# A change to a kernel

A Trainium2 kernel in raw Bass. Each change is traced through the code before it is run; then its result is given, and at the end why.

## The kernel

This version passes the check below. Lines that stand in the diff are not repeated here, as marked.

~~~python
from contextlib import ExitStack
import concourse.bass as bass
from concourse import mybir
F32 = mybir.dt.float32
F32R = mybir.dt.float32r
BF16 = mybir.dt.bfloat16
I32 = mybir.dt.int32
U32 = mybir.dt.uint32
ALU = mybir.AluOpType
ACT = mybir.ActivationFunctionType
P = 128
LOG_P = 7
QUAD = 32
GROUP = P // QUAD
TILES = 2
# ... lines 16 to 21 stand in the diff
    return [0] + [1 + f for f in range(nemb) if f not in TABLED] + [1 + f for f in TABLED]
def dlrm_tower(nc, dense, ids, tables, w1, w2, b2, w3, out):
    B = dense.shape[0]
    NEMB = len(tables)
    NF = NEMB + 1
    order = feature_order(NEMB)
    NT = len(TABLED)
    NG = NF - NT
    H1, H2 = w1.shape[2], w2.shape[1]
    PASSES = B // (P * TILES)
    NS = P * TILES
    TG = -(-NG // FPB)
    UNITS = P // (GROUP * UNIT)
    SHIFTS = (NF - 1) // 2
    ZC = 3
    ZR = NF * SHIFTS // ZC
    C1, O1, O2 = ZC + 1, H1 // P, H2 // P
    QS = NS // GROUP
    GT = P // GROUP
    TC = STAGE // P
    ROWS = [tables[f].shape[0] for f in TABLED]
# ... lines 43 to 67 stand in the diff
        def psum(name, shape):
            return ctx.enter_context(nc.psum_tensor(name, shape, F32))
        def sem(name):
            return ctx.enter_context(nc.semaphore(name))
        idx = sb("idx", [P, TILES, NEMB], I32)
        emb = sb("emb", [P, TILES, NG, P])
        xt = sb("xt", [P, TILES, P, QUAD])
# ... lines 75 to 84 stand in the diff
        zs_lo = sb("zs_lo", [P, C1, NS], F32R)
        w1_hi = sb("w1_hi", [P, C1, H1], F32R)
        w1_lo = sb("w1_lo", [P, C1, H1], F32R)
        w2_hi = sb("w2_hi", [P, O1, H2], F32R)
        w2_lo = sb("w2_lo", [P, O1, H2], F32R)
        w3s = sb("w3s", [P, O2])
        b2s = sb("b2s", [P, O2])
# ... lines 92 to 116 stand in the diff
        ids_loaded = sem("ids_loaded")
        halves_step = sem("halves_step")
        ids_turned_full = sem("ids_turned_full")
        ids_turned_taken = sem("ids_turned_taken")
        xt_padded = sem("xt_padded")
        bias_step = sem("bias_step")
        idx_ready = [sem(f"idx_ready{k}") for k in range(TILES)]
        dense_ready = [sem(f"dense_ready{k}") for k in range(TILES)]
        tile_opened = sem("tile_opened")
        gathered = [[sem(f"gathered{k}_{g}") for g in range(TG)] for k in range(TILES)]
        ring_full = sem("ring_full")
        ring_taken = sem("ring_taken")
        idb_opened = sem("idb_opened")
        idb_full = sem("idb_full")
        onehot_made = sem("onehot_made")
        z_full = [sem(f"z_full{e}") for e in range(2)]
        z_taken = [sem(f"z_taken{e}") for e in range(2)]
# ... lines 134 to 146 stand in the diff
            cuts = sorted({0, NF} | {c * ZR - at for c in range(ZC) if 0 < c * ZR - at < NF})
            READ += [(shift, a, b, (at + a) % ZR, (at + a) // ZR) for a, b in zip(cuts, cuts[1:])]
        READS = len(READ)
        def i_is(i, n):
            return isinstance(i, int) and i == n
        def turned(g):
            return range(g * FPB, min(NG, (g + 1) * FPB))
# ... lines 154 to 160 stand in the diff
            def load_tile(i, k):
                t = TILES * i + k
                sp.dma_start(idx[:, k, :], ids_t[bass.ds(t, 1), :, :].rearrange("a p f -> p (a f)")
                             ).then_inc(idx_ready[k], 16)
                sp.dma_start(emb[:, k, 0, :], dense_t[bass.ds(t, 1), :, :].rearrange("a p d -> p (a d)")
                             ).then_inc(dense_ready[k], 16)
# ... lines 167 to 193 stand in the diff
                    sp.sem_inc(sp_passed, 1)
                if not (isinstance(i, int) and i == 0):
                    sp.wait_ge(bounce_read, 16 * READS * i)
                    sp.sem_inc(sp_passed, 1)
                rows = bounce.rearrange("j n m s -> (j n) m s")
                sp.dma_start(rows[:, 0:NF, :], zb[:]).then_inc(bounce_written, 16)
                sp.dma_start(rows[:, NF:NF + SHIFTS, :], zb[:, 0:SHIFTS, :]).then_inc(bounce_written, 16)
            def bounce_in(i):
                sp.wait_ge(bounce_written, 32 * i + 32)
                sp.sem_inc(sp_passed, 1)
                if isinstance(i, int) and i == 0:
                    sp.wait_ge(bias_step, 1)
                else:
                    sp.wait_ge(zs_lo_made, i)
                flat = bounce.rearrange("j n m s -> j (n m s)")
                step = (NF + SHIFTS + 1) * QS
                for shift, n0, n1, row, chunk in READ:
                    diagonal = flat[:, shift * QS:shift * QS + NF * step].rearrange("j (n x) -> n j x", x=step)
                    sp.dma_start(zs[row:row + n1 - n0, chunk, :].rearrange("n (j s) -> n j s", s=QS),
                                 diagonal[n0:n1, :, 0:QS]).then_inc(bounce_read, 16)
            def next_tile(i, k):
                sp.wait_ge(ring_full, fill_number(i, ("turn", k, TG - 1)) + 1)
                sp.sem_inc(sp_passed, 1)
                load_tile(i + 1, k)
            def one_pass(i):
                bounce_out(i - 1)
                next_tile(i, 0)
                bounce_in(i - 1)
                next_tile(i, 1)
            next_tile(0, 0)
            next_tile(0, 1)
            one_pass(1)
            with sp.Fori(LAG, PASSES - 1) as i:
                one_pass(i)
            for i in (PASSES - 2, PASSES - 1):
                bounce_out(i)
                bounce_in(i)
            sp.wait_ge(bounce_read, 16 * READS * PASSES)
# ... lines 232 to 238 stand in the diff
            if kind == "w2":
                return [w[:, :, :].rearrange("p c o -> p (c o)") for w in (w2_hi, w2_lo)]
            return [w[:, x:x + WPC, :].rearrange("p c o -> p (c o)") for w in (w1_hi, w1_lo)]
        @block.gpsimd
        def _(pool):
            def gather_tile(i, k):
                pool.wait_ge(idx_ready[k], 16 * i + 16)
                pool.sem_inc(tile_opened, 1)
                for g in range(TG):
                    for x in turned(g):
                        if x == 0:
                            continue
                        f = order[x] - 1
                        pool.indirect_dma_start(
                            emb[:, k, x, :], None, tables[f],
                            bass.IndirectOffsetOnAxis(ap=idx[:, k, f:f + 1].bitcast(U32), axis=0),
                        ).then_inc(gathered[k][g], 16)
            nc.gpsimd.memset(ident[:], 0.0).then_inc(consts_zero, 1)
            nc.gpsimd.memset(pick[:], 0.0).then_inc(consts_zero, 1)
            nc.gpsimd.iota(row_of_int[:], pattern=[[P, TC]], base=0, channel_multiplier=1).then_inc(consts_made, 1)
            pool.wait_ge(consts_zero, 2)
# ... lines 260 to 270 stand in the diff
                    gather_tile(i, k)
        def take_z(eng, copy, e, i, k, u):
            if k == 0 and u == e and not (isinstance(i, int) and i == 0):
                eng.wait_ge(bounce_written, 32 * i)
            eng.wait_ge(z_full[e], ZU * i + (k * UNITS + u) // 2 + 1)
            s0 = k * GT + u * UNIT
            for j in range(GROUP):
                last = copy(zb[QUAD * j:QUAD * (j + 1), :, s0:s0 + UNIT],
                            zps[e][QUAD * j:QUAD * (j + 1), :, j * NF:(j + 1) * NF].rearrange("p g m -> p m g"))
            last.then_inc(z_taken[e], 1)
        @block.vector
# ... lines 282 to 293 stand in the diff
            def split_h1(i, x):
                n = 2 * (i - LAG) + x + 1
                dve.wait_ge(h1_hi_made, n)
                nc.vector.scalar_tensor_tensor(
# ... lines 298 to 330 stand in the diff
                                        ALU.logical_shift_right).then_inc(halves_step, 1)
                nc.vector.tensor_scalar(halves_int[:, :, NT + n], ids_all[:, :, f], P - 1, None,
                                        ALU.bitwise_and).then_inc(halves_step, 1)
            dve.wait_ge(halves_step, 2 * NT)
            nc.vector.tensor_copy(halves, halves_int).then_inc(halves_step, 1)
            dve.wait_ge(consts_made, 3)
            nc.vector.tensor_copy(row_of[:], row_of_int[:]).then_inc(halves_step, 1)
# ... lines 338 to 347 stand in the diff
            with dve.Fori(LAG, PASSES - 1) as i:
                one_pass(i, mlp=True, last=False)
            one_pass(PASSES - 1, mlp=True, last=True)
            for x in range(2):
                split_h1(PASSES, x)
            split_zs(PASSES)
            for x in range(2):
                split_h1(PASSES + 1, x)
        @block.scalar
        def _(act):
            def take_turn(i, k, g):
# ... lines 359 to 372 stand in the diff
                act.wait_ge(ring_full, fill_number(i, what) + 1)
                nc.scalar.activation(h1_hi[:, 2 * x:2 * x + 2, :].rearrange("p o s -> p (o s)"),
                                     ring[bank(i, what)][:], ACT.Relu).then_inc(h1_hi_made, 1)
                act.wait_ge(h1_lo_made, 2 * (i - LAG) + x + 1)
                act.sem_inc(ring_taken, 1)
# ... lines 378 to 383 stand in the diff
                last.then_inc(ring_taken, 1)
            def take_l3(i):
# ... lines 386 to 405 stand in the diff
                elif what[0] == "l2":
# ... lines 407 to 435 stand in the diff
                nc.scalar.copy(ids_turned[:, e * w:(e + 1) * w], zps[e][0:2 * NT, :, :].rearrange("p t s -> p (t s)")
                               ).then_inc(ids_turned_taken, 1)
# ... lines 438 to 454 stand in the diff
                n = fill_number(i, what)
                if not isinstance(n, int) or n >= RING:
                    pe.wait_ge(ring_taken, n - RING + 1)
                return ring[bank(i, what)]
            def turn(i, k, g):
                ps = open_bank(i, ("turn", k, g))
                n = len([x for x in turned(g) if x > 0])
                pe.wait_ge(gathered[k][g], 16 * n * i + 16 * n)
                if g == 0:
                    pe.wait_ge(dense_ready[k], 16 * i + 16)
                for x, f in enumerate(turned(g)):
                    last = nc.tensor.transpose(ps[:, x * P:(x + 1) * P], emb[:, k, f, :], ident[:])
                last.then_inc(ring_full, 1)
            def broadcast_ids(i, pair):
                done = NT * i + 2 * pair
                if not isinstance(done, int) or done > 0:
# ... lines 471 to 477 stand in the diff
                ps = open_bank(i, ("look", t))
                pe.wait_ge(onehot_made, NT * i + t + 1)
# ... lines 480 to 486 stand in the diff
                e, nth = u % 2, (k * UNITS + u) // 2
                if not (isinstance(i, int) and i == 0 and nth == 0):
                    pe.wait_ge(z_taken[e], ZU * i + nth)
# ... lines 490 to 497 stand in the diff
                nc.tensor.matmul(ps, w_hi, x_hi, start=first, stop=False)
                nc.tensor.matmul(ps, w_hi, x_lo, start=False, stop=False)
                return nc.tensor.matmul(ps, w_lo, x_hi, start=False, stop=last_one)
            def layer1(i, x):
                ps = open_bank(i, ("l1", x))
                pe.wait_ge(zs_lo_made, i - LAG + 1)
                for o in range(2 * x, 2 * x + 2):
                    for c in range(C1):
                        kk = ZR + 1 if c == 0 else ZR if c < ZC else P
                        cols = slice(o * P, (o + 1) * P)
                        last = split_product(ps[:, (o % 2) * NS:(o % 2 + 1) * NS], w1_hi[0:kk, c, cols],
                                             w1_lo[0:kk, c, cols], zs_hi[0:kk, c, :], zs_lo[0:kk, c, :],
                                             c == 0, c == C1 - 1)
                last.then_inc(ring_full, 1)
            def layer2(i):
                ps = open_bank(i, ("l2",))
                pe.wait_ge(h1_lo_made, 2 * (i - LAG) + 2)
                for o in range(O2):
                    for c in range(O1):
                        cols = slice(o * P, (o + 1) * P)
                        last = split_product(ps[:, o * NS:(o + 1) * NS], w2_hi[:, c, cols], w2_lo[:, c, cols],
                                             h1_hi[:, c, :], h1_lo[:, c, :], c == 0, c == O1 - 1)
                last.then_inc(ring_full, 1)
            def layer3(i):
                ps = open_bank(i, ("l3",))
                pe.wait_ge(ring_taken, fill_number(i, ("l2",)) + 1)
                for c in range(O2):
                    last = nc.tensor.matmul(ps[0:1, 0:NS], w3s[:, c:c + 1], h2[:, c, :],
                                            start=(c == 0), stop=(c == O2 - 1))
                last.then_inc(ring_full, 1)
            def layer(i, what):
                if what[0] == "l1":
                    layer1(i, what[1])
                elif what[0] == "l2":
                    layer2(i)
# ... lines 533 to 561 stand in the diff
                one_pass(i, mlp=True, last=False)
            one_pass(PASSES - 1, mlp=True, last=True)
            for i in (PASSES, PASSES + 1):
                for what in LAST:
                    layer(i, what)
def kernel(**inputs):
# ... lines 568 to 574 stand in the diff
        return nc.dram_tensor(name, arrays[name].shape, mybir.dt.from_np(arrays[name].dtype),
                              kind="ExternalInput").ap()
    ids = inputs["ids"]
    n = ids.shape[1] + 1
    order = feature_order(n - 1)
    w1 = np.asarray(inputs["W_top1"])
    pairs = n * (n - 1) // 2
    chunks = 3
    per = pairs // chunks
    w1_chunks = np.zeros((P, chunks + 1, w1.shape[1]), w1.dtype)
    for row in range(pairs):
        shift, a = row // n + 1, row % n
        b = (a + shift) % n
        lo, hi = min(order[a], order[b]), max(order[a], order[b])
        w1_chunks[row % per, row // per] = w1[lo * n - lo * (lo + 1) // 2 + hi - lo - 1]
    w1_chunks[per, 0] = np.asarray(inputs["b_top1"])
    w1_chunks[:, chunks] = w1[pairs:]
    args = dict(
        dense=dram("dense", inputs["r_dense"]), ids=dram("ids", ids),
        tables=[dram(f"tbl_{f}", inputs[f"tbl_{f}"]) for f in range(n - 1)],
        w1=dram("w1", w1_chunks),
        w2=dram("w2", inputs["W_top2"]),
        b2=dram("b2", np.asarray(inputs["b_top2"]).reshape(-1, P).T),
        w3=dram("w3", np.asarray(inputs["W_top3"]).reshape(-1, P).T),
    )
    out = nc.dram_tensor("scores", (ids.shape[0], 1), F32, kind="ExternalOutput").ap()
    dlrm_tower(nc, out=out, **args)
    r = run_bass_kernel_spmd(nc, [arrays], core_ids=[0])
    return r.results[0]["scores"]
~~~

## The check

Each version is built for the chip and then run in the instruction-level simulator with its race detector on. The run must end, and the outputs must be finite and agree with the reference within bounds. A version can fail by a data race, a semaphore race, a deadlock, NaN or inf, wrong values, a read of memory that it has not written, or a refusal by the build. The simulator fills memory that was never written with NaN and refuses most reads of bytes that still belong to an earlier tile.

## Change 1, to the kernel above

~~~diff
--- before.py
+++ after.py
@@ -16,6 +16,7 @@
 FPB = 4
 UNIT = 8
 RING = 3
+BUFS = 4
 STAGE = 8 * P
 TABLED = [6, 7, 8, 9, 20, 21, 22]
 def feature_order(nemb):
@@ -43,25 +44,30 @@
     ids_t = ids.rearrange("(t p) f -> t p f", p=P)
     dense_t = dense.rearrange("(t p) d -> t p d", p=P)
     out_row = out.rearrange("b a -> a b")
-    MLP = {1: ("l1", 0), 3: ("l1", 1), 4: ("l2",), 5: ("l3",)}
+    LAST = [("l1", 0), ("l1", 1), ("l2",), ("l3",)]
     LAG = 2
-    def fills(mlp):
-        o = [("turn", 0, g) for g in range(TG)]
-        for t in range(NT):
-            o += [("look", t)] + ([MLP[t]] if mlp and t in MLP else [])
-        return o + [("turn", 1, g) for g in range(TG)]
-    FIRST, STEADY, LAST = fills(False), fills(True), list(MLP.values())
-    assert len(STEADY) % RING == 0
+    TURN0, TURN1 = ([("turn", k, g) for g in range(TG)] for k in range(TILES))
+    LOOKS = [("look", t) for t in range(NT)]
+    FILLS = {
+        "first": LOOKS + TURN0 + TURN1,
+        "second": TURN0 + LOOKS + TURN1,
+        "steady": TURN0 + LOOKS[:BUFS] + LAST[0:1] + LOOKS[BUFS:] + TURN1 + LAST[1:],
+        "last": TURN0 + LOOKS[:BUFS] + LAST[0:1] + LOOKS[BUFS:] + LAST[1:] + TURN1,
+    }
+    assert len(FILLS["steady"]) % RING == 0
+    def kind_of(i):
+        return {0: "first", 1: "second", PASSES - 1: "last"}.get(i, "steady") if isinstance(i, int) else "steady"
     def fill_number(i, what):
         if isinstance(i, int) and i < LAG:
-            return len(FIRST) * i + FIRST.index(what)
+            return len(FILLS["first"]) * i + FILLS[kind_of(i)].index(what)
+        before = len(FILLS["first"]) * LAG
         if isinstance(i, int) and i >= PASSES:
-            return len(FIRST) * LAG + len(STEADY) * (PASSES - LAG) + len(LAST) * (i - PASSES) + LAST.index(what)
-        return (i - LAG) * len(STEADY) + len(FIRST) * LAG + STEADY.index(what)
+            return before + len(FILLS["steady"]) * (PASSES - LAG) + len(LAST) * (i - PASSES) + LAST.index(what)
+        return (i - LAG) * len(FILLS["steady"]) + before + FILLS[kind_of(i)].index(what)
     def bank(i, what):
         if isinstance(i, int):
             return fill_number(i, what) % RING
-        return (len(FIRST) * LAG + STEADY.index(what)) % RING
+        return (len(FILLS["first"]) * LAG + FILLS["steady"].index(what)) % RING
     with ExitStack() as ctx:
         def sb(name, shape, dt=F32):
             return ctx.enter_context(nc.sbuf_tensor(name, shape, dt))
@@ -75,10 +81,10 @@
         ident = sb("ident", [P, P])
         row_of_int = sb("row_of_int", [P, TC], I32)
         row_of = sb("row_of", [P, TC])
-        pick = sb("pick", [2 * NT, NT, P], BF16)
+        pick = sb("pick", [2 * NT, NT], BF16)
         ids_turned = sb("ids_turned", [2 * NT, B], BF16)
         table = sb("table", [P, NT, 2, TC, P], F32R)
-        onehot = sb("onehot", [P, 2, TC, NS], F32R)
+        onehot = sb("onehot", [P, BUFS, TC, NS], F32R)
         zb = sb("zb", [P, NF, QS])
         zs = sb("zs", [P, C1, NS])
         zs_hi = sb("zs_hi", [P, C1, NS], F32R)
@@ -92,25 +98,28 @@
         h1_hi = sb("h1_hi", [P, O1, NS], F32R)
         h1_lo = sb("h1_lo", [P, O1, NS], F32R)
         h2 = sb("h2", [P, O2, NS])
-        yrow = sb("yrow", [1, NS])
+        yrow = h2[0:1, 0, :]
         ring = [psum(f"ring{r}", [P, 512]) for r in range(RING)]
         idb = psum("idb", [P, 2, NS])
         zps = [psum(f"zps{e}", [P, UNIT, P]) for e in range(2)]
         bounce = nc.dram_tensor("bounce", (GROUP, QUAD, NF + SHIFTS, QS), F32, kind="Internal").ap()
-        scratch = xt[:, 1, :, :].rearrange("p s f -> p (s f)")
         NB_T = B // P
-        ids_all = scratch[:, 0:NB_T * NEMB].bitcast(I32).rearrange("p (t f) -> p t f", f=NEMB)
-        at = NB_T * NEMB
-        halves_int = scratch[:, at:at + NB_T * 2 * NT].bitcast(I32).rearrange("p (t h) -> p t h", h=2 * NT)
-        at += NB_T * 2 * NT
-        halves = scratch[:, at:at + NB_T * 2 * NT].rearrange("p (t h) -> p t h", h=2 * NT)
-        stage = [zs[:, :, :].rearrange("p c s -> p (c s)"), zb[:, :, :].rearrange("p m s -> p (m s)")[:, 0:STAGE]]
+        ids_all = zb[:, :, :].rearrange("p m s -> p (m s)")[:, STAGE:STAGE + NB_T * NEMB].bitcast(I32).rearrange(
+            "p (t f) -> p t f", f=NEMB)
+        halves_int = h2[:, 0, 0:NB_T * 2 * NT].bitcast(I32).rearrange("p (t h) -> p t h", h=2 * NT)
+        halves = h2[:, 1, 0:NB_T * 2 * NT].rearrange("p (t h) -> p t h", h=2 * NT)
+        flat_emb = emb[:, TILES - 1, :, :].rearrange("p f d -> p (f d)")
+        stage = [zs[:, :, :].rearrange("p c s -> p (c s)"), zb[:, :, :].rearrange("p m s -> p (m s)")[:, 0:STAGE],
+                 flat_emb[:, P:P + STAGE], flat_emb[:, P + STAGE:P + 2 * STAGE]]
         WPC = STAGE // H1
         PIECES = [("table", t) for t in range(NT)] + [("w2", 0)] + [("w1", c) for c in range(0, C1, WPC)]
+        STAGE_OF = [n if n < len(stage) else n % 2 for n in range(len(PIECES))]
+        def piece_before(n):
+            return max([x for x in range(n) if STAGE_OF[x] == STAGE_OF[n]], default=None)
         consts_zero = sem("consts_zero")
         consts_made = sem("consts_made")
         stage_zero = sem("stage_zero")
-        stage_loaded = [sem(f"stage_loaded{h}") for h in range(2)]
+        stage_loaded = [sem(f"stage_loaded{h}") for h in range(len(stage))]
         piece_hi = sem("piece_hi")
         piece_lo = sem("piece_lo")
         small_loaded = sem("small_loaded")
@@ -134,13 +143,13 @@
         sp_passed = sem("sp_passed")
         bounce_written = sem("bounce_written")
         bounce_read = sem("bounce_read")
-        dense_copied = sem("dense_copied")
+        dense_placed = sem("dense_placed")
         zs_hi_made = sem("zs_hi_made")
         zs_lo_made = sem("zs_lo_made")
         h1_hi_made = sem("h1_hi_made")
         h1_lo_made = sem("h1_lo_made")
         y_made = sem("y_made")
-        y_written = sem("y_written")
+        yrow_free = sem("yrow_free")
         READ = []
         for shift in range(1, SHIFTS + 1):
             at = (shift - 1) * NF
@@ -154,7 +163,7 @@
         PAIR_FILLS = -(-NT // 2)
         ZU = TILES * UNITS // 2
         def last_before(t):
-            return max(x for x in range(NT) if x % 2 == t % 2)
+            return max(x for x in range(NT) if x % BUFS == t % BUFS)
         block = ctx.enter_context(nc.Block())
         @block.sync
         def _(sp):
@@ -167,27 +176,27 @@
             for k in range(TILES):
                 load_tile(0, k)
             sp.dma_start(ids_all, ids.rearrange("(t p) f -> p t f", p=P)).then_inc(ids_loaded, 16)
-            sp.dma_start(w3s[:], w3).then_inc(small_loaded, 16)
-            sp.dma_start(b2s[:], b2).then_inc(small_loaded, 16)
+            sp.wait_ge(stage_zero, len(stage))
             for n, (kind, x) in enumerate(PIECES):
-                sp.wait_ge(stage_zero, 2)
-                if n >= 2:
-                    sp.wait_ge(piece_lo, n - 1)
-                loaded = stage_loaded[n % 2]
+                if piece_before(n) is not None:
+                    sp.wait_ge(piece_lo, piece_before(n) + 1)
+                loaded, to = stage_loaded[STAGE_OF[n]], stage[STAGE_OF[n]]
                 if kind == "table":
                     full = ROWS[x] // P
-                    view = stage[n % 2].rearrange("p (c d) -> p c d", d=P)
+                    view = to.rearrange("p (c d) -> p c d", d=P)
                     sp.dma_start(view[:, 0:full, :], tables[TABLED[x]][0:full * P, :].rearrange("(c p) d -> p c d", p=P)
                                  ).then_inc(loaded, 16)
                     if ROWS[x] > full * P:
                         sp.dma_start(view[0:ROWS[x] - full * P, full, :], tables[TABLED[x]][full * P:ROWS[x], :]
                                      ).then_inc(loaded, 16)
                 elif kind == "w2":
-                    sp.dma_start(stage[n % 2].rearrange("p (c o) -> p c o", o=H2), w2.rearrange("(c p) o -> p c o", p=P)
+                    sp.dma_start(to.rearrange("p (c o) -> p c o", o=H2), w2.rearrange("(c p) o -> p c o", p=P)
                                  ).then_inc(loaded, 16)
                 else:
-                    sp.dma_start(stage[n % 2].rearrange("p (c o) -> p c o", o=H1), w1[:, x:x + WPC, :]
+                    sp.dma_start(to.rearrange("p (c o) -> p c o", o=H1), w1[:, x:x + WPC, :]
                                  ).then_inc(loaded, 16)
+            sp.dma_start(w3s[:], w3).then_inc(small_loaded, 16)
+            sp.dma_start(b2s[:], b2).then_inc(small_loaded, 16)
             def bounce_out(i):
                 for e in range(2):
                     sp.wait_ge(z_taken[e], ZU * i + ZU)
@@ -232,7 +241,7 @@
         def piece_dmas(kind, x):
             return 2 if kind == "table" and ROWS[x] % P else 1
         def piece_loaded(n):
-            return 16 * sum(piece_dmas(*PIECES[x]) for x in range(n % 2, n + 1, 2))
+            return 16 * sum(piece_dmas(*PIECES[x]) for x in range(n + 1) if STAGE_OF[x] == STAGE_OF[n])
         def piece_split(kind, x):
             if kind == "table":
                 return [table[:, x, h, :, :].rearrange("p c d -> p (c d)") for h in range(2)]
@@ -260,11 +269,13 @@
             nc.gpsimd.affine_select(out=ident[:], in_=ident[:], compare_op=ALU.not_equal, fill=1.0, base=0,
                                     pattern=[[-1, P]], channel_multiplier=1).then_inc(consts_made, 1)
             nc.gpsimd.affine_select(out=pick[:], in_=pick[:], compare_op=ALU.not_equal, fill=float(P), base=0,
-                                    pattern=[[-1, NT], [0, P]], channel_multiplier=1).then_inc(consts_zero, 1)
+                                    pattern=[[-1, NT]], channel_multiplier=1).then_inc(consts_zero, 1)
             pool.wait_ge(consts_zero, 3)
             nc.gpsimd.affine_select(out=pick[:], in_=pick[:], compare_op=ALU.not_equal, fill=1.0, base=-NT,
-                                    pattern=[[-1, NT], [0, P]], channel_multiplier=1).then_inc(consts_made, 1)
+                                    pattern=[[-1, NT]], channel_multiplier=1).then_inc(consts_made, 1)
             for k in range(TILES):
+                if k == TILES - 1:
+                    pool.wait_ge(piece_lo, 1 + max(n for n, s in enumerate(STAGE_OF) if s >= 2))
                 gather_tile(0, k)
             with pool.Fori(1, PASSES) as i:
                 for k in range(TILES):
@@ -282,12 +293,12 @@
         def _(dve):
             def make_onehot(i, t):
                 dve.wait_ge(idb_full, PAIR_FILLS * i + t // 2 + 1)
-                if t >= 2:
-                    dve.wait_ge(ring_full, fill_number(i, ("look", t - 2)) + 1)
+                if t >= BUFS:
+                    dve.wait_ge(ring_full, fill_number(i, ("look", t - BUFS)) + 1)
                 elif not (isinstance(i, int) and i == 0):
                     dve.wait_ge(ring_full, fill_number(i - 1, ("look", last_before(t))) + 1)
                 nc.vector.tensor_tensor(
-                    onehot[:, t % 2, :, :],
+                    onehot[:, t % BUFS, :, :],
                     idb[:, t % 2, :].unsqueeze(1).to_broadcast([P, TC, NS]),
                     row_of[:].unsqueeze(2).to_broadcast([P, TC, NS]),
                     ALU.is_equal).then_inc(onehot_made, 1)
@@ -298,33 +309,53 @@
                     out=h1_lo[:, 2 * x:2 * x + 2, :].rearrange("p o s -> p (o s)"), in0=ring[bank(i, ("l1", x))][:],
                     scalar=0.0, in1=h1_hi[:, 2 * x:2 * x + 2, :].rearrange("p o s -> p (o s)").bitcast(F32),
                     op0=ALU.max, op1=ALU.subtract).then_inc(h1_lo_made, 1)
+            def place_dense(i):
+                dve.wait_ge(ring_taken, fill_number(i, ("turn", 1, TG - 1)) + 1)
+                if not i_is(i, 0):
+                    dve.wait_ge(zs_lo_made, i)
+                for k in range(TILES):
+                    nc.vector.tensor_copy(zs[:, ZC, :].rearrange("p (j k g) -> p k j g", j=GROUP, k=TILES)[:, k],
+                                          xt[:, k, :, 0].rearrange("p (g j) -> p j g", j=GROUP)
+                                          ).then_inc(dense_placed, 1)
             def split_zs(i):
                 dve.wait_ge(zs_hi_made, i)
                 nc.vector.tensor_tensor(zs_lo[:], zs[:], zs_hi[:].bitcast(F32), ALU.subtract).then_inc(zs_lo_made, 1)
             def piece_to_lo(n):
                 hi, lo = piece_split(*PIECES[n])
                 dve.wait_ge(piece_hi, n + 1)
-                nc.vector.tensor_tensor(lo, stage[n % 2], hi.bitcast(F32), ALU.subtract).then_inc(piece_lo, 1)
+                nc.vector.tensor_tensor(lo, stage[STAGE_OF[n]], hi.bitcast(F32), ALU.subtract).then_inc(piece_lo, 1)
             def one_pass(i, mlp, last):
-                for t in range(2, NT):
+                for t in range(BUFS, NT):
                     make_onehot(i, t)
-                    if mlp and t - 1 in MLP and MLP[t - 1][0] == "l1":
-                        split_h1(i, MLP[t - 1][1])
-                    if i_is(i, 0) and NT + t - 2 < len(PIECES):
-                        piece_to_lo(NT + t - 2)
                 if i_is(i, 0):
+                    for n in range(NT, len(PIECES)):
+                        piece_to_lo(n)
                     dve.wait_ge(piece_lo, len(PIECES))
                     nc.vector.memset(zs[:], 1.0).then_inc(bias_step, 1)
+                    dve.wait_ge(bias_step, 1)
+                if mlp:
+                    split_h1(i, 0)
                 if not last:
                     make_onehot(i + 1, 0)
+                take_z(dve, nc.vector.tensor_copy, 0, i, 0, 0)
+                if not last:
                     make_onehot(i + 1, 1)
+                if mlp:
+                    split_h1(i, 1)
+                take_z(dve, nc.vector.tensor_copy, 0, i, 0, 2)
+                if not last:
+                    make_onehot(i + 1, 2)
                 if not i_is(i, 0):
                     split_zs(i)
-                for k in range(TILES):
-                    for u in range(0, UNITS, 2):
-                        take_z(dve, nc.vector.tensor_copy, 0, i, k, u)
+                if not last:
+                    place_dense(i)
+                    make_onehot(i + 1, 3)
+                take_z(dve, nc.vector.tensor_copy, 0, i, 1, 0)
+                take_z(dve, nc.vector.tensor_copy, 0, i, 1, 2)
+                if last:
+                    place_dense(i)
             for piece in stage:
-                nc.vector.memset(piece, 0.0).then_inc(stage_zero, 1)
+                nc.vector.memset(piece[:, min(ROWS) // P * P:], 0.0).then_inc(stage_zero, 1)
             dve.wait_ge(ids_loaded, 16)
             for n, f in enumerate(TABLED):
                 nc.vector.tensor_scalar(halves_int[:, :, n], ids_all[:, :, f], LOG_P, None,
@@ -338,10 +369,8 @@
             dve.wait_ge(halves_step, 2 * NT + 2)
             for n in range(NT):
                 piece_to_lo(n)
-                if n == 1:
-                    make_onehot(0, 0)
-                    make_onehot(0, 1)
-            dve.wait_ge(ids_turned_taken, 2)
+                if n < BUFS:
+                    make_onehot(0, n)
             nc.vector.memset(xt[:, :, :, NF:QUAD], 0.0).then_inc(xt_padded, 1)
             one_pass(0, mlp=False, last=False)
             one_pass(1, mlp=False, last=False)
@@ -359,14 +388,18 @@
                 what = ("turn", k, g)
                 fs = turned(g)
                 act.wait_ge(ring_full, fill_number(i, what) + 1)
+                if g == 0 and not i_is(i, 0):
+                    act.wait_ge(dense_placed, TILES * i)
                 nc.scalar.copy(xt[:, k, :, fs[0]:fs[-1] + 1],
                                ring[bank(i, what)][:, 0:len(fs) * P].rearrange("p (f s) -> p s f", f=len(fs))
                                ).then_inc(ring_taken, 1)
+            def take_turns(i, k):
+                for g in range(TG):
+                    take_turn(i, k, g)
             def take_look(i, t):
                 what = ("look", t)
                 act.wait_ge(ring_full, fill_number(i, what) + 1)
-                nc.scalar.copy(xt[:, :, :, NG + t],
-                               ring[bank(i, what)][:, 0:NS].rearrange("p (k s) -> p k s", k=TILES)
+                nc.scalar.copy(xt[:, :, :, NG + t], ring[bank(i, what)][:, 0:NS].rearrange("p (k s) -> p k s", k=TILES)
                                ).then_inc(ring_taken, 1)
             def take_l1(i, x):
                 what = ("l1", x)
@@ -378,6 +411,7 @@
             def take_l2(i):
                 what = ("l2",)
                 act.wait_ge(ring_full, fill_number(i, what) + 1)
+                act.wait_ge(yrow_free, 16 * (i - LAG) + 16)
                 for o in range(O2):
                     last = nc.scalar.activation(h2[:, o, :], ring[bank(i, what)][:, o * NS:(o + 1) * NS], ACT.Relu,
                                                 bias=b2s[:, o:o + 1])
@@ -386,20 +420,18 @@
                 what = ("l3",)
                 act.wait_ge(ring_full, fill_number(i, what) + 1)
                 n = i - LAG
-                if not i_is(n, 0):
-                    act.wait_ge(y_written, 16 * n)
-                nc.scalar.copy(yrow[:].rearrange("o (k g j) -> o j k g", k=TILES, j=GROUP),
+                nc.scalar.copy(yrow.rearrange("o (k g j) -> o j k g", k=TILES, j=GROUP),
                                ring[bank(i, what)][0:1, 0:NS].rearrange("o (j k g) -> o j k g", k=TILES, j=GROUP)
                                ).then_inc(ring_taken, 1)
                 act.wait_ge(ring_taken, fill_number(i, what) + 1)
-                act.dma_start(out_row[:, bass.ds(NS * n, NS)], yrow[:]).then_inc(y_written, 16)
+                act.dma_start(out_row[:, bass.ds(NS * n, NS)], yrow).then_inc(yrow_free, 16)
             def split_zs(i):
                 act.wait_ge(bounce_read, 16 * READS * i)
-                act.wait_ge(dense_copied, TILES * i)
+                act.wait_ge(dense_placed, TILES * i)
                 nc.scalar.copy(zs_hi[:], zs[:]).then_inc(zs_hi_made, 1)
             def piece_to_hi(n):
-                act.wait_ge(stage_loaded[n % 2], piece_loaded(n))
-                nc.scalar.copy(piece_split(*PIECES[n])[0], stage[n % 2]).then_inc(piece_hi, 1)
+                act.wait_ge(stage_loaded[STAGE_OF[n]], piece_loaded(n))
+                nc.scalar.copy(piece_split(*PIECES[n])[0], stage[STAGE_OF[n]]).then_inc(piece_hi, 1)
             def take_mlp(i, what):
                 if what[0] == "l1":
                     take_l1(i, what[1])
@@ -407,29 +439,35 @@
                     take_l2(i)
                 else:
                     take_l3(i)
-            def one_pass(i, mlp):
-                for g in range(TG):
-                    take_turn(i, 0, g)
+            def one_pass(i, mlp, last=False):
+                if not i_is(i, 0):
+                    take_turns(i, 0)
                 for t in range(NT):
                     take_look(i, t)
-                    if mlp and t in MLP:
-                        take_mlp(i, MLP[t])
-                    if i_is(i, 0) and NT + t < len(PIECES):
-                        piece_to_hi(NT + t)
-                for g in range(TG):
-                    take_turn(i, 1, g)
+                    if mlp and t == BUFS - 1:
+                        take_l1(i, 0)
                 if i_is(i, 0):
+                    for n in range(NT, len(PIECES)):
+                        piece_to_hi(n)
+                    take_turns(i, 0)
                     act.wait_ge(bias_step, 1)
-                else:
+                if not last:
+                    take_turns(i, 1)
+                take_z(act, nc.scalar.copy, 1, i, 0, 1)
+                if mlp:
+                    take_l1(i, 1)
+                take_z(act, nc.scalar.copy, 1, i, 0, 3)
+                if not i_is(i, 0):
                     split_zs(i)
-                    act.wait_ge(zs_lo_made, i)
-                act.wait_ge(ring_taken, fill_number(i, ("turn", 1, TG - 1)) + 1)
-                for k in range(TILES):
-                    nc.scalar.copy(zs[:, ZC, :].rearrange("p (j k g) -> p k j g", j=GROUP, k=TILES)[:, k],
-                                   xt[:, k, :, 0].rearrange("p (g j) -> p j g", j=GROUP)).then_inc(dense_copied, 1)
-                for k in range(TILES):
-                    for u in range(1, UNITS, 2):
-                        take_z(act, nc.scalar.copy, 1, i, k, u)
+                if mlp:
+                    take_l2(i)
+                if last:
+                    take_l3(i)
+                    take_turns(i, 1)
+                take_z(act, nc.scalar.copy, 1, i, 1, 1)
+                if mlp and not last:
+                    take_l3(i)
+                take_z(act, nc.scalar.copy, 1, i, 1, 3)
             act.wait_ge(ids_turned_full, 1)
             for e in range(2):
                 w = UNIT * P
@@ -438,17 +476,19 @@
             for n in range(NT):
                 piece_to_hi(n)
             act.wait_ge(small_loaded, 32)
+            act.sem_inc(yrow_free, 16)
             act.wait_ge(xt_padded, 1)
             one_pass(0, mlp=False)
             one_pass(1, mlp=False)
-            with act.Fori(LAG, PASSES) as i:
+            with act.Fori(LAG, PASSES - 1) as i:
                 one_pass(i, mlp=True)
+            one_pass(PASSES - 1, mlp=True, last=True)
             for what in LAST:
                 take_mlp(PASSES, what)
             split_zs(PASSES)
             for what in LAST:
                 take_mlp(PASSES + 1, what)
-            act.wait_ge(y_written, 16 * PASSES)
+            act.wait_ge(yrow_free, 16 * PASSES + 16)
         @block.tensor
         def _(pe):
             def open_bank(i, what):
@@ -471,7 +511,7 @@
                     pe.wait_ge(onehot_made, done)
                     pe.sem_inc(idb_opened, 1)
                 for t in range(2 * pair, min(NT, 2 * pair + 2)):
-                    last = nc.tensor.matmul(idb[:, t % 2, :], pick[:, t, :], ids_turned[:, bass.ds(i * NS, NS)],
+                    last = nc.tensor.matmul(idb[:, t % 2, :], pick[:, t:t + 1].to_broadcast([2 * NT, P]), ids_turned[:, bass.ds(i * NS, NS)],
                                             start=True, stop=True)
                 last.then_inc(idb_full, 1)
             def look_up(i, t):
@@ -480,7 +520,7 @@
                 for c in range(TC):
                     kk = min(P, ROWS[t] - c * P)
                     for h in range(2):
-                        last = nc.tensor.matmul(ps[:, 0:NS], table[0:kk, t, h, c, :], onehot[0:kk, t % 2, c, :],
+                        last = nc.tensor.matmul(ps[:, 0:NS], table[0:kk, t, h, c, :], onehot[0:kk, t % BUFS, c, :],
                                                 start=(c == 0 and h == 0), stop=(c == TC - 1 and h == 1))
                 last.then_inc(ring_full, 1)
             def products(i, k, u):
@@ -490,8 +530,7 @@
                 for g in range(UNIT):
                     s = (u * UNIT + g) * GROUP
                     last = nc.tensor.matmul(
-                        zps[e][:, g, 0:GROUP * NF],
-                        xt[:, k, s:s + GROUP, :].rearrange("p s f -> p (s f)"),
+                        zps[e][:, g, 0:GROUP * NF], xt[:, k, s:s + GROUP, :].rearrange("p s f -> p (s f)"),
                         xt[:, k, s:s + GROUP, 0:NF], start=True, stop=True)
                 last.then_inc(z_full[e], 1)
             def split_product(ps, w_hi, w_lo, x_hi, x_lo, first, last_one):
@@ -533,29 +572,55 @@
                 else:
                     layer3(i)
             def one_pass(i, mlp, last):
-                for g in range(TG):
-                    turn(i, 0, g)
+                if not i_is(i, 0):
+                    for g in range(TG):
+                        turn(i, 0, g)
                 for t in range(NT):
-                    if t % 2 == 1 and t + 1 < NT:
-                        broadcast_ids(i, (t + 1) // 2)
                     look_up(i, t)
-                    if mlp and t in MLP:
-                        layer(i, MLP[t])
+                    if t % 2 == 1 and BUFS < t + 3 - 1 and t + 3 < NT:
+                        broadcast_ids(i, (t + 3) // 2)
+                    if mlp and t == BUFS - 1:
+                        layer(i, ("l1", 0))
                 if not last:
                     broadcast_ids(i + 1, 0)
-                for g in range(TG):
-                    turn(i, 1, g)
+                if i_is(i, 0):
+                    for g in range(TG):
+                        turn(i, 0, g)
+                if not last:
+                    for g in range(TG):
+                        turn(i, 1, g)
+                pe.wait_ge(ring_taken, fill_number(i, (("turn", 0, TG - 1) if i_is(i, 0) else ("look", NT - 1))) + 1)
+                products(i, 0, 0)
+                products(i, 0, 1)
+                if mlp:
+                    layer(i, ("l1", 1))
+                if not last:
+                    broadcast_ids(i + 1, 1)
+                products(i, 0, 2)
+                products(i, 0, 3)
+                if mlp:
+                    layer(i, ("l2",))
+                if last:
+                    layer(i, ("l3",))
+                    for g in range(TG):
+                        turn(i, 1, g)
                 pe.wait_ge(ring_taken, fill_number(i, ("turn", 1, TG - 1)) + 1)
-                for k in range(TILES):
-                    for u in range(UNITS):
-                        products(i, k, u)
+                products(i, 1, 0)
+                products(i, 1, 1)
+                if not last:
+                    broadcast_ids(i + 1, 2)
+                    if mlp:
+                        layer(i, ("l3",))
+                products(i, 1, 2)
+                products(i, 1, 3)
             pe.wait_ge(consts_made, 3)
             pe.wait_ge(halves_step, 2 * NT + 2)
             for t in range(NB_T):
                 last = nc.tensor.transpose(zps[t // UNIT][0:2 * NT, t % UNIT, :], halves[:, t, :], ident[:])
             last.then_inc(ids_turned_full, 1)
             pe.wait_ge(ids_turned_taken, 2)
-            broadcast_ids(0, 0)
+            for pair in range(BUFS // 2 + 1):
+                broadcast_ids(0, pair)
             one_pass(0, mlp=False, last=False)
             one_pass(1, mlp=False, last=False)
             with pe.Fori(LAG, PASSES - 1) as i:
@@ -568,7 +633,7 @@
     import numpy as np
     import concourse.bacc as bacc
     from concourse.bass_utils import run_bass_kernel_spmd
-    nc = bacc.Bacc("TRN2", target_bir_lowering=False, num_devices=1)
+    nc = bacc.Bacc("TRN2", target_bir_lowering=False, num_devices=1, dynamic_dma_scratch_size=8192)
     arrays = {}
     def dram(name, a):
         arrays[name] = np.ascontiguousarray(a)
~~~

### Trace

1. Hunks in order.
- Constants and fills: `BUFS = 4`; `FILLS` by pass kind replaces `FIRST`/`STEADY`; `fill_number` and `bank` follow.
- Buffers: `pick` loses its last axis, `onehot` goes from 2 to 4 slots, and `yrow` becomes a row of `h2`. `ids_all` moves into `zb`, and `halves_int`/`halves` move into `h2`. `stage` grows to 4, two of them in `emb[:, 1]`, with `STAGE_OF` and `piece_before`.
- Semaphores: `dense_copied` becomes `dense_placed`, `y_written` becomes `yrow_free`.
- SP: piece loop rewritten; the `w3s`/`b2s` loads move from before that loop to after it.
- Pool: 2-D `pick` fill; the tile 1 gather waits for `piece_lo`.
- DVE: `make_onehot` modulo 4, new `place_dense`, reordered pass, shorter stage memsets.
- ACT: reordered passes, yrow waits, peeled last pass.
- PE: broadcast stationary operand, reordered pass, three initial id broadcasts.
- Builder: `dynamic_dma_scratch_size=8192`.

2. Sizes. With 26 tables, NF=27, NT=7, NG=20, TG=5, UNITS=4, NS=256, STAGE=1024, TC=8, C1=4. The `l1` code uses `x` in 0..1 with two output chunks each, so O1=4 and H1=512. `WPC = STAGE // H1` is 2. `PIECES` is tables 0–6, w2 as 7, w1 as 8 and 9: ten entries. `halves` goes through two 8-slot `zps`, so B=2048 fits with NB_T=16 and PASSES=8.

3. Space. `onehot` is 4·8·256·4 = 32768 bytes, a growth of 16384. Adding the visible buffers: `table` 57344, `xt` 32768, `onehot` 32768, `emb` 20480, `w1` pair 16384, `zs` trio 12288, `w2` pair and `h1` pair 8192 each, `zb` 6912, `ids_turned` 4096, `h2` 2048, small ones about 800. That is about 197.5 KiB, more than 5 KiB under the roughly 208 KiB the Trainium skill's SBUF page gives as usable. PSUM stays at 3 + 1 + 4 banks. Closed.

4. Do fill numbers match the order of PE and ACT? Pass 0: both run looks, turn 0, turn 1, as `"first"`. Pass 1: turn 0, looks, turn 1. Steady: turn 0, looks 0–3, `l1` 0, looks 4–6, turn 1, `l1` 1, `l2`, `l3` on both; length 21, divisible by 3. Last pass: `l1` 1, `l2`, `l3`, then turn 1 on both, matching `"last"`, also length 21. Closed.

5. Is an onehot slot rewritten while read? `last_before` gives 4, 5, 6, 3 for t=0..3, each the last user of that slot, and `make_onehot` waits for that `ring_full`. For idb, pair 2 of pass i+1 waits `onehot_made` 7(i+1)+4, reached by `make_onehot(i + 1, 3)`, which DVE issues before `take_z(dve, ..., 1, 0)`. Pair 3 follows look 3. No cycle in a middle pass.

6. The aliases. `halves` in `h2` is read by the initial transposes, long before `take_l2` first writes it. `yrow` shares `h2[0:1, 0, :]`: `take_l3` writes after the l3 matmuls end, and `take_l2` waits `16 * (i - LAG) + 16`, met by the initial 16 plus one DMA per earlier result. `ids_all` occupies `zb` elements 1024 to 1440, past the stage, within 1728. Closed.

7. Stage slots. `STAGE_OF` = [0,1,2,3,0,1,0,1,0,1]. Pool waits `piece_lo` ≥ 4 before gathering tile 1, which frees slots 2 and 3. Dense lands at `emb[:, 1, 0]`, below the `P` offset of stage 2. `kk = min(P, ROWS[t] - c * P)` over TC=8 must stay positive, so every table exceeds 896 rows; the memset from `min(ROWS) // P * P` therefore leaves only whole chunks that the loads fill. Closed.

8. New operand `pick[:, t:t + 1].to_broadcast([2 * NT, P])`: a stationary bf16 operand of column step 0. The Trainium skill's TensorE page gives fast weight load a step range of -1,023 to 1,024, which contains 0. No refusal follows.

9. Can the startup run through? SP's loop waits `sp.wait_ge(piece_lo, piece_before(n) + 1)`. By hand:
- n=0..3: no wait.
- n=4: `piece_lo` 1. n=5: 2. n=6: 5. n=7: `piece_before` is 5, so 6.
- n=8: `piece_before` is 6, so 7.
- n=9: `piece_before` is 7, so 8.
Only after n=9 does SP issue the `w3s` and `b2s` loads that raise `small_loaded`.

10. Who brings `piece_lo` to 8? DVE's `piece_to_lo(7)`, which waits `dve.wait_ge(piece_hi, n + 1)`, here 8. The eighth `piece_hi` comes from ACT's `piece_to_hi(7)`. ACT's setup runs `for n in range(NT): piece_to_hi(n)`, pieces 0 to 6, so `piece_hi` is 7. Its next line is `act.wait_ge(small_loaded, 32)`. `piece_to_hi(7)` lies in `one_pass(0)`, in `for n in range(NT, len(PIECES))`, behind that wait.

11. Does another path break the ring? `small_loaded` is raised only by the two moved loads. In the earlier order they preceded the piece loop, so the ACT wait was harmless. DVE's first seven pieces, the onehots and PE's id broadcasts all proceed: `idb_full` and `onehot_made` do not depend on `small_loaded`. So `piece_lo` does reach 7 and SP passes n=8, but it stops at n=9 wanting 8. ACT stops at `small_loaded` 0 of 32. DVE goes on to `make_onehot(0, 4)`, needs `ring_full` from look 0, and eventually stops at `piece_hi` 8. PE stops when ring banks are not taken, because ACT takes no look. No other increment of `piece_lo` or `piece_hi` is printed.

12. Does any fault come earlier? The startup traffic before the stall is ordered: `stage_zero` 4 precedes every piece load, each `piece_hi` follows its `stage_loaded`, and each `onehot` of pass 0 follows its table's low half on DVE, with the high half covered by the `piece_hi` wait. Nothing earlier shows as a race or unwritten read.

13. Forecast. The steady schedule appears sound, but setup holds a cycle certain on every schedule: SP at piece 9 needs `piece_lo` 8, which needs ACT's piece 7, which sits behind `small_loaded`, which SP raises only after piece 9. The kernel should hang in the first microseconds of useful work, before any output.

Verdict before the run: it deadlocks (chance of passing: 3 in 100).

### Result

The version deadlocked.

~~~text
DeadlockException: Deadlock detected!
simulate(): machine quiescent with 5 timeline(s) still parked — deadlock:
  Core 0: PE waits for ACT, ACT waits for SP, SP waits for DVE, DVE waits for PE.
  The program has branches, so an instruction said to be still to come may never run.
  Core 0: PE is stuck at I-1325 (EventSemaphore, just before kernel.py:523): ring_taken (Sem132) is 0 and must be >= 1. ACT I-851 (TensorCopy, kernel.py:402) would add 1, but comes 2 instructions after I-848, where ACT is stuck; 83 more instructions would add to it.
  Core 0: ACT is stuck at I-848 (EventSemaphore, just before kernel.py:402): small_loaded (Sem109) is 0 and must be >= 32. SP I-81 (DMACopy, kernel.py:198) would add 16, but comes 1 instruction after I-80, where SP is stuck; 1 more instruction would add to it.
  Core 0: SP is stuck at I-80 (DMACopy, kernel.py:196): piece_lo (Sem108) is 7 and must be >= 8. DVE I-582 (TensorTensor, kernel.py:326) would add 1, but comes 2 instructions after I-579, where DVE is stuck; 2 more instructions would add to it.
  Core 0: DVE is stuck at I-579 (EventSemaphore, just before kernel.py:300): idb_full (Sem134) is 3 and must be >= 4. PE I-1344 (Matmult, kernel.py:514) would add 1, but comes 18 instructions after I-1325, where PE is stuck; 12 more instructions would add to it.
  Core 0: PL is stuck at I-404 (EventSemaphore, just before kernel.py:261): idx_ready0 (Sem116) is 16 and must be >= 32. SP I-85 (DMACopy, kernel.py:172) would add 16, but comes 4 instructions after I-80, where SP is stuck; 2 more instructions would add to it.
~~~

## Trying a fix

Steps 9 to 11 found this ring: SP holds at `piece_lo` 7 of 8, and ACT at `small_loaded` 0 of 32. A repair must let `piece_to_hi(7)` precede ACT's wait. Moving that wait keeps the late loads; `b2s` is first read in `take_l2`, at pass `LAG`.

~~~diff
--- before.py
+++ after.py
@@ -476,9 +476,9 @@
             for n in range(NT):
                 piece_to_hi(n)
-            act.wait_ge(small_loaded, 32)
             act.sem_inc(yrow_free, 16)
             act.wait_ge(xt_padded, 1)
             one_pass(0, mlp=False)
             one_pass(1, mlp=False)
+            act.wait_ge(small_loaded, 32)
             with act.Fori(LAG, PASSES - 1) as i:
                 one_pass(i, mlp=True)
~~~

ACT can take the looks of pass 0 and split piece 7, so DVE raises `piece_lo` to 8 and SP issues piece 9 and both small loads. The moved wait still precedes every read of `b2s`, and `layer3` reads `w3s` only after ACT's `l2` increment of `ring_taken`. No space or count changes. The remaining risk is a fault in the reordered passes, which the run never reached; their fill orders and waits agree by hand. Chance of passing: 88 in 100.

The patched version passed the check.

The run confirms that all passes complete with correct results once the wait is moved (simulator only, not run on a chip). The patch cures the fault and keeps the late loads and the reordered passes. It gives up nothing, and no other printed wait needs the same mending. The sentence that a repair "must let `piece_to_hi(7)` precede ACT's wait" is too strict: moving the two small loads back before SP's piece loop would also open the ring, at the price of the late loads. The forecast's "which the run never reached" is too wide: the first run had PE at look 3 and DVE in `make_onehot(0, 6)`, both inside the reordered pass 0.

## Why change 1 failed

The deciding rule comes from the code and the message: each engine takes its waits in program order, so a wait cannot end if the increment it needs lies behind another wait of the same cycle. The hangs page of the Trainium skill names an unsatisfiable set of waits as a cause of hangs, so a chip would hang too (not run). Before the change both small loads preceded SP's piece loop, which kept ACT's wait out of any cycle.

The trace in hindsight. The forecast of a deadlock was right, and steps 9 and 10 decided it.

Step 11 is false where DVE "eventually stops at `piece_hi` 8". DVE never gets there: `make_onehot(0, 6)` needs `idb_full` 6 // 2 + 1 = 4, and the value is 3. Also false there is that the onehots and PE's id broadcasts "all proceed" and that `idb_full` and `onehot_made` "do not depend on `small_loaded`". Pair 3, and so the seventh onehot, follows look 3, whose bank waits for ACT's first take behind that wait. The ring printed therefore closes through PE; the one in step 10, through `piece_hi`, also exists in the code. Moving ACT's wait opens both.

Step 2's "With 26 tables" rests on a shape not printed, as do the sums built on it; the cycle needs only the ten pieces, seven of them tables. The first result left open whether a later fault was hidden; the pass of the patched version shows none that the check finds.

To carry over. When a load moves behind a loop of waits on its issuing queue, find every wait on that load's semaphore and check that no engine must pass it before it can feed that loop.
